# A change to a kernel

A Trainium2 kernel in Tile for eight cores. Each change is traced through the code before it is run; then its result is given, and at the end why.

## The reference

~~~python
import numpy as np
import jax
import jax.numpy as jnp
def _softmax(x, axis=-1):
    return jax.nn.softmax(x, axis=axis)
def _gelu(x):
    return jax.nn.gelu(x, approximate=True)
def _silu(x):
    return jax.nn.silu(x)
def _sigmoid(x):
    return jax.nn.sigmoid(x)
def _layernorm(x, axis=-1, eps=1e-05):
    m = jnp.mean(x, axis=axis, keepdims=True)
    v = jnp.var(x, axis=axis, keepdims=True)
    return (x - m) / jnp.sqrt(v + eps)
def _scatter_add(tgt, idx, src, axis=0):
    return tgt.at[idx].add(src)
def _segment_sum(src, seg, n):
    return jax.ops.segment_sum(src, seg, n)
kernel_name = 'mk_macaron_d1_jaxref_r4_9c28f5'
def setup_float32(seed: int=0):
    np.random.seed(seed)
    _w = jnp.asarray
    def _L0_attn_setup():
        import jax, jax.numpy as jnp
        import numpy as np
        E = 256
        HID = 256
        H = 16
        D = HID // H
        ROPE_BASE = 10000.0
        def _rope(t):
            S = t.shape[2]
            inv_freq = 1.0 / ROPE_BASE ** (jnp.arange(0, D, 2, dtype=jnp.float32) / D)
            ang = jnp.arange(S, dtype=jnp.float32)[:, None] * inv_freq[None, :]
            cos, sin = (jnp.cos(ang), jnp.sin(ang))
            t1, t2 = (t[..., 0::2], t[..., 1::2])
            r1 = t1 * cos - t2 * sin
            r2 = t1 * sin + t2 * cos
            return jnp.stack([r1, r2], axis=-1).reshape(t.shape).astype(t.dtype)
        key = jax.random.key(0)
        ks = jax.random.split(key, 7)
        sc_in = 1.0 / np.sqrt(E)
        sc_hid = 1.0 / np.sqrt(HID)
        return {'x': jax.random.normal(ks[0], (2, 512, E), dtype=jnp.float32), 'Wq': jax.random.normal(ks[1], (HID, E), dtype=jnp.float32) * sc_in, 'Wk': jax.random.normal(ks[2], (HID, E), dtype=jnp.float32) * sc_in, 'Wv': jax.random.normal(ks[3], (HID, E), dtype=jnp.float32) * sc_in, 'bv': jax.random.normal(ks[4], (HID,), dtype=jnp.float32) * sc_in, 'Wo': jax.random.normal(ks[5], (E, HID), dtype=jnp.float32) * sc_hid, 'bo': jax.random.normal(ks[6], (E,), dtype=jnp.float32) * sc_hid}
    _L0_attn_in = _L0_attn_setup()
    def _L0_ffn_setup():
        import jax, jax.numpy as jnp
        import numpy as np
        import math
        BETA = 0.9
        THRESHOLD = 1.0
        NUM_STEPS = 5
        ALPHA = 2.0
        @jax.custom_vjp
        def spike_fn(u):
            return (u > 0).astype(u.dtype)
        def _spike_fwd(u):
            return (spike_fn(u), u)
        def _spike_bwd(u, g):
            s = jnp.pi / 2.0 * ALPHA * u
            return (g * (ALPHA / 2.0) / (1.0 + s * s),)
        spike_fn.defvjp(_spike_fwd, _spike_bwd)
        key = jax.random.key(0)
        k1, k2, k3 = jax.random.split(key, 3)
        n_embd = 256
        x = jax.random.normal(k1, (4, 512, n_embd), dtype=jnp.float32)
        W_fc = jax.random.normal(k2, (4 * n_embd, n_embd), dtype=jnp.float32) / math.sqrt(n_embd)
        W_proj = jax.random.normal(k3, (n_embd, 4 * n_embd), dtype=jnp.float32) / math.sqrt(4 * n_embd)
        return {'x': x, 'W_fc': W_fc, 'W_proj': W_proj}
    _L0_ffn_in = _L0_ffn_setup()
    _d = {'L0_attn_x': _L0_attn_in['x'], 'L0_attn_Wq': _L0_attn_in['Wq'], 'L0_attn_Wk': _L0_attn_in['Wk'], 'L0_attn_Wv': _L0_attn_in['Wv'], 'L0_attn_bv': _L0_attn_in['bv'], 'L0_attn_Wo': _L0_attn_in['Wo'], 'L0_attn_bo': _L0_attn_in['bo'], 'L0_ffn_W_fc': _L0_ffn_in['W_fc'], 'L0_ffn_W_proj': _L0_ffn_in['W_proj']}
    _x0 = _d['L0_attn_x']
    _d['L0_attn_x'] = jax.random.normal(jax.random.fold_in(jax.random.key(0), 1), (2, 2048, 256), dtype=_x0.dtype)
    del _x0
    return _d
def reference_float32(L0_attn_x, L0_attn_Wq, L0_attn_Wk, L0_attn_Wv, L0_attn_bv, L0_attn_Wo, L0_attn_bo, L0_ffn_W_fc, L0_ffn_W_proj):
    def _L0_attn_ref(x, Wq, Wk, Wv, bv, Wo, bo):
        import jax, jax.numpy as jnp
        import numpy as np
        E = 256
        HID = 256
        H = 16
        D = HID // H
        ROPE_BASE = 10000.0
        def _rope(t):
            S = t.shape[2]
            inv_freq = 1.0 / ROPE_BASE ** (jnp.arange(0, D, 2, dtype=jnp.float32) / D)
            ang = jnp.arange(S, dtype=jnp.float32)[:, None] * inv_freq[None, :]
            cos, sin = (jnp.cos(ang), jnp.sin(ang))
            t1, t2 = (t[..., 0::2], t[..., 1::2])
            r1 = t1 * cos - t2 * sin
            r2 = t1 * sin + t2 * cos
            return jnp.stack([r1, r2], axis=-1).reshape(t.shape).astype(t.dtype)
        B, S, _ = x.shape
        scale = 1.0 / np.sqrt(D)
        q = jnp.einsum('bse,he->bsh', x, Wq).reshape(B, S, H, D).transpose(0, 2, 1, 3)
        k = jnp.einsum('bse,he->bsh', x, Wk).reshape(B, S, H, D).transpose(0, 2, 1, 3)
        v = (jnp.einsum('bse,he->bsh', x, Wv) + bv).reshape(B, S, H, D).transpose(0, 2, 1, 3)
        q = _rope(q)
        k = _rope(k)
        scores = jnp.einsum('bhsd,bhtd->bhst', q, k) * scale
        causal = jnp.triu(jnp.ones((S, S), dtype=bool), k=1)
        scores = jnp.where(causal, -jnp.inf, scores)
        probs = jax.nn.softmax(scores, axis=-1)
        out = jnp.einsum('bhst,bhtd->bhsd', probs, v)
        out = out.transpose(0, 2, 1, 3).reshape(B, S, HID)
        return jnp.einsum('bsh,eh->bse', out, Wo) + bo
    def _L0_ffn_ref(x, W_fc, W_proj):
        import jax, jax.numpy as jnp
        import numpy as np
        import math
        BETA = 0.9
        THRESHOLD = 1.0
        NUM_STEPS = 5
        ALPHA = 2.0
        @jax.custom_vjp
        def spike_fn(u):
            return (u > 0).astype(u.dtype)
        def _spike_fwd(u):
            return (spike_fn(u), u)
        def _spike_bwd(u, g):
            s = jnp.pi / 2.0 * ALPHA * u
            return (g * (ALPHA / 2.0) / (1.0 + s * s),)
        spike_fn.defvjp(_spike_fwd, _spike_bwd)
        h = jnp.square(jax.nn.relu(jnp.einsum('bsd,fd->bsf', x, W_fc)))
        y = jnp.einsum('bsf,df->bsd', h, W_proj)
        def step(mem, _):
            reset = jax.lax.stop_gradient(spike_fn(mem - THRESHOLD))
            mem_new = BETA * mem + y - reset * THRESHOLD
            spk = spike_fn(mem_new - THRESHOLD)
            return (mem_new, spk)
        mem0 = jnp.zeros_like(y)
        _, spks = jax.lax.scan(step, mem0, None, length=NUM_STEPS)
        return jnp.sum(spks, axis=0) / NUM_STEPS
    x = L0_attn_x
    x = x + 0.5 * _L0_ffn_ref(_layernorm(x, axis=-1), L0_ffn_W_fc, L0_ffn_W_proj)
    x = x + _L0_attn_ref(_layernorm(x, axis=-1), L0_attn_Wq, L0_attn_Wk, L0_attn_Wv, L0_attn_bv, L0_attn_Wo, L0_attn_bo)
    x = x + 0.5 * _L0_ffn_ref(_layernorm(x, axis=-1), L0_ffn_W_fc, L0_ffn_W_proj)
    return x
_drawn_inputs = setup_float32
def setup_float32(seed=0):
    import zlib
    import numpy as np
    out = dict(_drawn_inputs(seed))
    spreads = {}
    factors = {}
    for name, (base, spread) in spreads.items():
        noise = np.random.default_rng([zlib.crc32(name.encode()), seed]).standard_normal(out[name].shape)
        drawn = base * np.exp(spread * noise) if base else spread * noise
        out[name] = jnp.asarray(drawn.astype(out[name].dtype))
    for name, factor in factors.items():
        out[name] = (out[name] * factor).astype(out[name].dtype)
    return out
def setup_inputs():
    return {k: jnp.asarray(v).astype(jnp.bfloat16) for k, v in setup_float32(0).items()}
def reference(**inputs):
    out = reference_float32(**{k: v.astype(jnp.float32) for k, v in inputs.items()})
    return jax.tree.map(lambda v: v.astype(jnp.bfloat16), out)
~~~

## The kernel

This version passes the check below.

~~~python
import ml_dtypes
import numpy as np
import concourse.bass as bass
from concourse import mybir
BF = mybir.dt.bfloat16
F32 = mybir.dt.float32
OP = mybir.AluOpType
ACT = mybir.ActivationFunctionType
AX = mybir.AxisListType
GB = 3
E = 256
NF = 1024
EPS = 1e-5
EXP_SCALE = 0.25
def input_shard_spec():
    return {}
def _spike_thresholds():
    beta, thr, steps = 0.9, 1.0, 5
    def count(y):
        m, n = 0.0, 0
        for _ in range(steps):
            reset = 1.0 if m > thr else 0.0
            m = beta * m + y - reset * thr
            n += 1 if m > thr else 0
        return n
    out = []
    for k in range(steps):
        lo, hi = 0.0, 4.0
        for _ in range(200):
            mid = 0.5 * (lo + hi)
            if count(mid) > k:
                hi = mid
            else:
                lo = mid
        out.append(float(lo))
    return out
def _rope_tables():
    h = np.arange(128) % 8
    inv = 1.0 / 10000.0 ** ((2 * h).astype(np.float64) / 16.0)
    tab = np.zeros((8, 128, 2, 2, 128), np.float32)
    for r in range(8):
        for hf in range(2):
            pos = 1024 * hf + 128 * r + np.arange(128)
            ang = (pos[None, :].astype(np.float32) * inv[:, None].astype(np.float32)).astype(np.float64)
            tab[r, :, hf, 0, :] = np.cos(ang)
            tab[r, :, hf, 1, :] = np.sin(ang)
    return tab.reshape(8 * 128, 512)
def kernel(tc, ins, outs):
    nc = tc.nc
    THR = _spike_thresholds()
    x_d, wq_d, wk_d, wv_d = ins["L0_attn_x"], ins["L0_attn_Wq"], ins["L0_attn_Wk"], ins["L0_attn_Wv"]
    bv_d, wo_d, bo_d = ins["L0_attn_bv"], ins["L0_attn_Wo"], ins["L0_attn_bo"]
    wfc_d, wpj_d = ins["L0_ffn_W_fc"], ins["L0_ffn_W_proj"]
    out_d = outs[0]
    rope_d = nc.inline_tensor(_rope_tables(), name="rope_tab")
    ident_d = nc.inline_tensor(np.eye(128).astype(ml_dtypes.bfloat16), name="ident_tab")
    pid = nc.sync.partition_id()
    import contextlib
    es = contextlib.ExitStack()
    with es:
        cst = es.enter_context(tc.tile_pool(name="cst", bufs=1))
        wk = es.enter_context(tc.tile_pool(name="wk", bufs=3))
        pp = es.enter_context(tc.tile_pool(name="pp", bufs=6))
        ps_s = es.enter_context(tc.tile_pool(name="ps_s", bufs=2, space=bass.MemoryType.PSUM))
        ps_a = es.enter_context(tc.tile_pool(name="ps_a", bufs=1, space=bass.MemoryType.PSUM))
        ps_m = es.enter_context(tc.tile_pool(name="ps_m", bufs=7 - 2 * GB, space=bass.MemoryType.PSUM))
        xs = {}
        for b in range(2):
            for hf in range(2):
                xs[b, hf] = cst.tile([128, E], BF, name=f"x_{b}_{hf}")
        def load_x(b, hf):
            nc.sync.dma_start(out=xs[b, hf][:], in_=x_d[b, bass.ds(pid * 128 + 1024 * hf, 128), :])
        ident = cst.tile([128, 128], BF, name="ident")
        wfc = cst.tile([128, 8, E], BF, name="wfc")
        wpj = cst.tile([128, 2, NF], BF, name="wpj")
        wqkv = cst.tile([128, 3, 2, E], BF, name="wqkv")
        rope = cst.tile([128, 2, 2, 128], F32, name="rope")
        wo = cst.tile([128, 2, E], BF, name="wo")
        bvr = cst.tile([1, E], BF, name="bvr")
        bo_t = cst.tile([128, E], BF, name="bo_t")
        bo10 = cst.tile([128, E], F32, name="bo10")
        x10 = {k: cst.tile([128, E], F32, name=f"x10_{k[0]}_{k[1]}") for k in xs}
        nc.scalar.dma_start(out=ident[:], in_=ident_d[:, :])
        nc.scalar.dma_start(out=wfc[:, 0:4, :], in_=wfc_d[0:512, :].rearrange("(t p) e -> p t e", p=128))
        nc.scalar.dma_start(out=wfc[:, 4:8, :], in_=wfc_d[512:1024, :].rearrange("(t p) e -> p t e", p=128))
        nc.scalar.dma_start(out=wpj[:], in_=wpj_d[:, :].rearrange("(t p) e -> p t e", p=128))
        load_x(0, 0)
        load_x(0, 1)
        for i, w in enumerate((wq_d, wk_d, wv_d)):
            nc.sync.dma_start(out=wqkv[:, i, :, :], in_=w[:, :].rearrange("(t p) e -> p t e", p=128))
        nc.sync.dma_start(
            out=rope[:].rearrange("p a b c -> p (a b c)"), in_=rope_d[bass.ds(pid * 128, 128), :]
        )
        nc.sync.dma_start(out=bvr[:], in_=bv_d[:].rearrange("(o e) -> o e", o=1))
        nc.sync.dma_start(out=wo[:], in_=wo_d[:, :].rearrange("(t p) e -> p t e", p=128))
        nc.sync.dma_start(out=bo_t[:], in_=bo_d[:].rearrange("(o e) -> o e", o=1).to_broadcast([128, E]))
        load_x(1, 0)
        load_x(1, 1)
        mhalf = cst.tile([128, 1], F32, name="mhalf")
        nc.gpsimd.memset(mhalf[:], -0.5)
        nthr = cst.tile([128, 5], F32, name="nthr")
        for k in range(5):
            nc.gpsimd.memset(nthr[:, k : k + 1], -THR[k])
        twohalf = cst.tile([128, 1], F32, name="twohalf")
        nc.gpsimd.memset(twohalf[:], 2.5)
        es.enter_context(tc.manual_schedule())
        full_cols = [0]
        tail = [False]
        idle = [True]
        cool = [0]
        bank_free = [0.0]
        LAST = (1, 1)
        qkr, vr, orv, gat = {}, {}, {}, {}
        for b in range(2):
            for hf in range(2):
                qkr[b, hf] = cst.tile([128, 8, 256], BF, name=f"qkr_{b}_{hf}")
                vr[b, hf] = cst.tile([16, 8, 2, 128], BF, name=f"vr_{b}_{hf}")
                if True:
                    gat[b, hf, 0] = cst.tile([128, 8, E], BF, name=f"gat_{b}_{hf}")
                for c in range(2):
                    orv[b, hf, c] = cst.tile([128, 8, 32], F32, name=f"orv_{b}_{hf}_{c}")
        vaug = {}
        for b in range(2):
            for hf in range(2):
                vaug[b, hf] = cst.tile([128, 8, 2, 32], BF, name=f"vaug_{b}_{hf}")
                nc.gpsimd.memset(vaug[b, hf][:], 1.0)
        for k in qkr:
            nc.vector.memset(qkr[k][:, :, 0:128], 0.0)
            nc.vector.memset(qkr[k][:, :, 128:256], 1.0)
        orv2 = {k: cst.tile([128, 8, 32], F32, name=f"orw_{k[0]}_{k[1]}_{k[2]}") for k in orv}
        gat2 = {k: cst.tile([128, 8, E], BF, name=f"gaw_{k[0]}_{k[1]}") for k in gat}
        flg = cst.tile([128, 8], F32, name="flg")
        safe = cst.tile([128, 1], F32, name="safe")
        ones = cst.tile([128, 1], F32, name="ones")
        nc.gpsimd.memset(ones[:], 1.0)
        flag_i = cst.tile([1, 1], mybir.dt.int32, name="flag_i")
        spread_sum = cst.tile([128, 4, 32], F32, name="spread_sum")
        nc.gpsimd.memset(spread_sum[:], 0.0)
        shared = [t[:] for g in (qkr, vr, orv, gat, orv2, gat2) for t in g.values()] + [flg[:]]
        cc = es.enter_context(
            tc.collective(replica_groups=[list(range(8))], shared_outs=shared, sems=22)
        )
        sem_i = [0]
        def next_sem():
            s = cc.sems[sem_i[0]]
            sem_i[0] += 1
            return s
        front_mode = [0]
        def scratch(dt, cols):
            n = 2048 // (4 if dt == F32 else 2)
            if front_mode[0] is not None:
                front_mode[0] += 1
                if front_mode[0] % 3:
                    return ps_s.tile([128, GB * n], dt, tag="s", name="psb")
            return ps_m.tile([128, n], dt, tag="m", name="pm")
        accs = ps_a.tile([128, 2, 256], F32, tag="acc", name="accs")
        wfcT = cst.tile([128, 2, NF], BF, name="wfcT")
        wpjT = cst.tile([128, 8, E], BF, name="wpjT")
        wqk = cst.tile([128, 2, 2, 2, 128], BF, name="wqk")
        wv = cst.tile([128, 2, 2, 128], BF, name="wv")
        woT = cst.tile([128, 2, E], BF, name="woT")
        woc = cst.tile([128, 2, 2, 128], BF, name="woc")
        bv_t = cst.tile([128, 2], F32, name="bv_t")
        bvp = cst.tile([1, 2, 128], BF, name="bvp")
        one = cst.tile([1, 1], BF, name="one")
        def w_fc(hh):
            ps = scratch(BF, 1024)
            for eh in range(2):
                for f in range(4):
                    o = (eh * 4 + f) * 128
                    nc.tensor.transpose(ps[:, o : o + 128], wfc[:, 4 * hh + f, 128 * eh : 128 * eh + 128], ident[:])
            nc.scalar.copy(wfcT[:, 0, 512 * hh : 512 * hh + 512], ps[:, 0:512])
            nc.vector.tensor_copy(wfcT[:, 1, 512 * hh : 512 * hh + 512], ps[:, 512:1024])
        def w_pj(hh):
            ps = scratch(BF, 1024)
            for f in range(4):
                for dh in range(2):
                    o = (f * 2 + dh) * 128
                    ft = 4 * hh + f
                    nc.tensor.transpose(ps[:, o : o + 128], wpj[:, dh, 128 * ft : 128 * ft + 128], ident[:])
            src = ps[:, 0:1024].rearrange("p (t e) -> p t e", t=4)
            (nc.vector.tensor_copy if hh else nc.scalar.copy)(wpjT[:, 4 * hh : 4 * hh + 4, :], src)
        def w_qkv(i):
            ps = scratch(BF, 512)
            for eh in range(2):
                for hh in range(2):
                    o = (eh * 2 + hh) * 128
                    nc.tensor.transpose(ps[:, o : o + 128], wqkv[:, i, hh, 128 * eh : 128 * eh + 128], ident[:])
            for eh in range(2):
                src = ps[:, eh * 256 : eh * 256 + 256]
                if i < 2:
                    src = src.rearrange("p (S u h two) -> p two u S h", S=8, u=2, two=2)
                    for par in range(2):
                        nc.scalar.copy(wqk[:, i, eh, par, :].rearrange("p (u S h) -> p u S h", u=2, S=8), src[:, par])
                else:
                    nc.scalar.copy(
                        wv[:, eh, :, :].rearrange("p u (S d) -> p u S d", S=8),
                        src.rearrange("p (S u d) -> p u S d", S=8, u=2),
                    )
        def w_bv():
            nc.vector.memset(one[:], 1.0)
            nc.vector.tensor_copy(
                bvp[:].rearrange("p u (S d) -> p u S d", S=8), bvr[:].rearrange("p (S u d) -> p u S d", S=8, u=2)
            )
            ps = scratch(F32, 2)
            for u in range(2):
                nc.tensor.matmul(ps[:, u : u + 1], bvp[:, u, :], one[:], start=True, stop=True)
            nc.vector.tensor_copy(bv_t[:], ps[:, 0:2])
        def w_o():
            wov = wo[:].rearrange("p t (S u d) -> p t u S d", S=8, u=2)
            for t in range(2):
                nc.gpsimd.tensor_copy(woc[:, t, :, :].rearrange("p u (S d) -> p u S d", S=8), wov[:, t])
            yield 1
            ps = scratch(BF, 512)
            for u in range(2):
                for t in range(2):
                    o = (u * 2 + t) * 128
                    nc.tensor.transpose(ps[:, o : o + 128], woc[:, t, u, :], ident[:])
            nc.vector.tensor_copy(woT[:].rearrange("p u e -> p (u e)"), ps[:, 0:512])
        def layer_norm(src, p0, n, out, eps, fast=False):
            rows = slice(p0, p0 + n)
            st = wk.tile([128, 6], F32, tag="st", name="st")
            mv = wk.tile([128, 2], F32, tag="mv", name="mv")
            rs = wk.tile([128, 2], F32, tag="rs", name="rs")
            xn = wk.tile([128, E], BF, tag="xn", name="xn")
            xnT = wk.tile([128, 2, 128], BF, tag="xnT", name="xnT")
            nc.vector.bn_stats(st[rows], src[rows])
            nc.vector.bn_aggr(mv[rows], st[rows])
            nc.vector.tensor_scalar_add(rs[rows, 0:1], mv[rows, 1:2], eps)
            nc.gpsimd.tensor_tensor(rs[rows, 1:2], rs[rows, 0:1], mhalf[rows], op=OP.pow)
            yield 1 if idle[0] or fast else 1.5
            nc.vector.tensor_scalar(
                xn[rows], src[rows], scalar1=mv[rows, 0:1], scalar2=rs[rows, 1:2], op0=OP.subtract, op1=OP.mult
            )
            if not (idle[0] or fast):
                yield 2
            pt = scratch(BF, 256)
            for eh in range(2):
                nc.tensor.transpose(
                    pt[:, 128 * eh : 128 * eh + n], xn[rows, 128 * eh : 128 * eh + 128], ident[rows, rows]
                )
            nc.vector.tensor_copy(
                xnT[:, :, 0:n], pt[:, 0:256].rearrange("p (a b) -> p a b", a=2)[:, :, 0:n]
            )
            out.append(xnT)
            yield 1
        def ffn(xnT, p0, n, resid, dst, fast=False, sign_count=False):
            rows = slice(p0, p0 + n)
            h = wk.tile([128, 8, 128], BF, tag="h", name="h")
            r = wk.tile([128, 8, 128], BF, tag="r", name="r")
            for half in range(2):
                pf = scratch(F32, 512)
                for f4 in range(4):
                    ft = half * 4 + f4
                    for eh in range(2):
                        nc.tensor.matmul(
                            pf[:, f4 * n : f4 * n + n],
                            wfcT[:, eh, 128 * ft : 128 * ft + 128],
                            xnT[:, eh, 0:n],
                            start=eh == 0,
                            stop=eh == 1,
                        )
                full_cols[0] += 8 * n
                rr = r[:, half * 4 : half * 4 + 4, 0:n]
                hh = h[:, half * 4 : half * 4 + 4, 0:n]
                pv = pf[:, 0 : 4 * n].rearrange("p (a b) -> p a b", a=4)
                if idle[0]:
                    nc.scalar.activation(rr, pv, ACT.Relu)
                    nc.vector.tensor_mul(hh, rr, rr)
                else:
                    nc.vector.tensor_scalar_max(rr, pv, 0.0)
                    nc.vector.tensor_mul(hh, rr, rr)
                yield 1
            if not idle[0]:
                yield 1
            py = scratch(F32, 512)
            for ft in range(8):
                nc.tensor.matmul(
                    py[rows, 0:E], h[:, ft, 0:n], wpjT[:, ft, :], start=ft == 0, stop=ft == 7
                )
                full_cols[0] += E
                if ft == 3 and not idle[0]:
                    yield -1
            if sign_count:
                sg = wk.tile([128, 5, E], BF, tag="sg", name="sg")
                for k in range(5):
                    nc.scalar.activation(sg[rows, k], py[rows, 0:E], ACT.Sign, bias=nthr[rows, k : k + 1])
                yield 1
                pc = scratch(F32, 512)
                for k in range(5):
                    nc.tensor.matmul(
                        pc[rows, 0:E], ident[rows, rows], sg[rows, k], start=k == 0, stop=k == 4
                    )
                nc.vector.scalar_tensor_tensor(
                    dst[rows], pc[rows, 0:E], 0.5, resid[rows], op0=OP.mult, op1=OP.add
                )
                yield 1
                return
            cur, src = resid, py
            spread = not idle[0]
            if spread:
                src = wk.tile([128, E], F32, tag="pyc", name="pyc")
                nc.vector.tensor_copy(src[rows], py[rows, 0:E])
                yield 0.5
            for k, t in enumerate(THR):
                nc.vector.scalar_tensor_tensor(
                    dst[rows], src[rows, 0:E], t, cur[rows], op0=OP.is_gt, op1=OP.add
                )
                cur = dst
                if spread and k in (1, 3):
                    yield 1.5
            yield 1.5
        x1s = {}
        staged = set()
        def stage1(b, hf, fast=False, sign_count=False):
            x = xs[b, hf]
            x1 = cst.tile([128, E], F32, name=f"x1_{b}_{hf}")
            o = []
            yield from layer_norm(x, 0, 128, o, EPS, fast)
            yield from ffn(o[0], 0, 128, x10[b, hf], x1, fast, sign_count)
            yield from layer_norm(x1, 0, 128, o, 100.0 * EPS, fast)
            xnT = o[1]
            t1 = wk.tile([128, 2, 2, 128], BF, tag="t1", name="t1")
            t2 = wk.tile([128, 2, 2, 128], BF, tag="t2", name="t2")
            qks = wk.tile([128, 2, 2, 128], BF, tag="qks", name="qks")
            pt = scratch(F32, 512)
            cool[0] = 0 if fast else 2
            full_cols[0] += 1024
            for par in range(2):
                for i in range(2):
                    c = (par * 2 + i) * 128
                    for eh in range(2):
                        nc.tensor.matmul(
                            pt[:, c : c + 128], wqk[:, i, eh, par, :], xnT[:, eh, :], start=eh == 0, stop=eh == 1
                        )
            for k, tt in enumerate((t1, t2)):
                tab = rope[:, hf, k, :].unsqueeze(1).to_broadcast([128, 4, 128])
                nc.vector.tensor_mul(
                    tt[:].rearrange("p a i t -> p (a i) t"), pt[:, 0:512].rearrange("p (a t) -> p a t", a=4), tab
                )
            nc.vector.tensor_sub(qks[:, 0], t1[:, 0], t2[:, 1])
            nc.vector.tensor_add(qks[:, 1], t1[:, 1], t2[:, 0])
            sem = next_sem()
            inc = 0
            for rep in range(2):
                for u in range(2):
                    g = 32 * (2 * rep + u)
                    inc += cc.remote_dma_broadcast_einops(
                        qkr[b, hf][g : g + 16, :, :],
                        qks[64 * u : 64 * u + 64, :, :, :].rearrange("p a i t -> p a (i t)"),
                        remote_sem=sem,
                        rearrange="R (S h) a f -> S (a h) R f",
                        sizes={"h": 8, "a": 2},
                    )
            yield 1
            pv = scratch(F32, 256)
            vs = wk.tile([128, 2, 128], BF, tag="vs", name="vs")
            for u in range(2):
                for eh in range(2):
                    nc.tensor.matmul(
                        pv[:, u * 128 : u * 128 + 128], wv[:, eh, u, :], xnT[:, eh, :], start=eh == 0, stop=eh == 1
                    )
            for u in range(2):
                if idle[0]:
                    nc.scalar.activation(
                        vs[:, u, :], pv[:, u * 128 : u * 128 + 128], ACT.Identity, bias=bv_t[:, u : u + 1]
                    )
                else:
                    nc.vector.tensor_scalar_add(vs[:, u, :], pv[:, u * 128 : u * 128 + 128], bv_t[:, u : u + 1])
            inc += cc.remote_dma_broadcast_einops(
                vr[b, hf][:], vs[:], remote_sem=sem, rearrange="R (S d) u f -> S d R u f"
            )
            cc.wait_inc(sem, inc, acquire=[qkr[b, hf][:], vr[b, hf][:]])
            nc.gpsimd.tensor_tensor(x1[:], x1[:], bo10[:], op=OP.add)
            x1s[b, hf] = x1
            yield 3
            pvt = scratch(BF, 256)
            for j in range(8):
                for u in range(2):
                    c = (j * 2 + u) * 16
                    nc.tensor.transpose(pvt[:, c : c + 16], vr[b, hf][0:16, j, u, :], ident[0:16, 0:16])
            nc.vector.tensor_copy(
                vaug[b, hf][:, :, :, 0:16], pvt[:, 0:256].rearrange("p (j u d) -> p j u d", j=8, u=2)
            )
            staged.add((b, hf))
        SAFE = 3.0
        def check_rows(rd, den):
            nc.gpsimd.tensor_tensor(spread_sum[:], spread_sum[:], rd, op=OP.add)
            nc.gpsimd.tensor_tensor(spread_sum[:], spread_sum[:], den, op=OP.add)
        def send_flag():
            v = wk.tile([128, 128], F32, tag="viol", name="viol")
            nc.vector.tensor_single_scalar(v[:], spread_sum[:].rearrange("p a i -> p (a i)"), SAFE, op=OP.is_lt)
            nc.vector.tensor_reduce(safe[:], v[:], axis=AX.X, op=OP.min)
            sem = next_sem()
            inc = cc.remote_dma_broadcast_einops(
                flg[:].unsqueeze(2), safe[:], remote_sem=sem, repeat="R p f -> S p R f"
            )
            cc.wait_inc(sem, inc, acquire=[flg[:]])
        def read_flag():
            ps = scratch(F32, 8)
            nc.tensor.matmul(ps[0:1, 0:8], ones[:], flg[:], start=True, stop=True)
            nc.vector.tensor_reduce(flag_i[:], ps[0:1, 0:8], axis=AX.X, op=OP.min)
            return nc.values_load(flag_i[:])
        def stage2(b, hf, ns, wait=1, orv=orv, gat=gat, out_sem=None):
            p0, m = 64 * ns[0], 64 * len(ns)
            onT = wk.tile([128, 2, 128], BF, tag="onT", name="onT")
            for k, n in enumerate(ns):
                ov = orv[b, hf, n][:].rearrange("p (a x) i -> p a x i", x=2)
                rd = wk.tile([128, 4, 32], F32, tag="rd", name="rd")
                nc.vector.reciprocal(rd[:], ov[:, :, 1, :])
                if out_sem is not None:
                    nc.vector.scalar_tensor_tensor(rd[:], ov[:, :, 1, :], 0.970000, rd[:], op0=OP.is_ge, op1=OP.mult)
                if out_sem is None:
                    check_rows(rd[:], ov[:, :, 1, :])
                nc.vector.tensor_mul(
                    onT[:, :, 64 * k : 64 * k + 64].rearrange("p u (n i) -> p u n i", n=2),
                    ov[:, :, 0, :].rearrange("p (u n) i -> p u n i", u=2),
                    rd[:].rearrange("p (u n) i -> p u n i", u=2),
                )
                if out_sem is None and (b, hf) == LAST and k + 1 == len(ns):
                    send_flag()
                yield wait + 0.5 if k + 1 < len(ns) else (1 if tail[0] else 2)
            rows = slice(p0, p0 + m)
            po = scratch(F32, 256)
            for u in range(2):
                nc.tensor.matmul(po[rows, 0:E], onT[:, u, 0:m], woT[:, u, :], start=u == 0, stop=u == 1)
            x2 = wk.tile([128, E], F32, tag="x2", name="x2")
            nc.vector.scalar_tensor_tensor(
                x2[rows], po[rows, 0:E], 10.0, x1s[b, hf][rows], op0=OP.mult, op1=OP.add
            )
            o = []
            yield from layer_norm(x2, p0, m, o, 100.0 * EPS)
            ot = wk.tile([128, E], BF, tag="ot", name="ot")
            yield from ffn(o[0], p0, m, x2, x2)
            if idle[0]:
                nc.scalar.mul(ot[rows], x2[rows], 0.1)
            else:
                nc.vector.tensor_scalar_mul(ot[rows], x2[rows], 0.1)
            sem = next_sem() if out_sem is None else out_sem
            key = (b, hf, ns[0])
            inc = cc.remote_dma_broadcast_einops(gat[key][:], ot[rows], remote_sem=sem, repeat="R p f -> S p R f")
            if out_sem is not None:
                return
            cc.wait_inc(sem, inc, acquire=[gat[key][:]])
            store(key, gat)
        def store(key, gat):
            b, hf, _ = key
            nc.sync.dma_start(
                out=out_d[b, 1024 * hf : 1024 * hf + 1024, :].rearrange("(R p) e -> p R e", p=128),
                in_=gat[key][:],
            )
        def unit_groups(hf):
            k0 = 8 * hf
            bank = {}
            for u in range(2):
                bank["A", u] = [(k0, u, 0, 0)]
                bank["B", u] = [(k0 + 1, u, 1, 0), (k0 + 7, u, 7, 448)]
                bank["C", u] = [(k0 + 2, u, 2, 0), (k0 + 6, u, 6, 384)]
                bank["D", u] = [(k0 + 3, u, 3, 0), (k0 + 5, u, 5, 320)]
                bank["E", u] = [(k0 + 4, u, 4, 0)]
            dg = [[("A", 0), ("A", 1), ("B", 0)], [("B", 1), ("C", 0), ("C", 1)], [("D", 0), ("D", 1)], [("E", 0), ("E", 1)]]
            groups = [([bank[k] for k in g], True) for g in dg]
            full = [[(kb, u, 0, 0)] for kb in range(8 * hf) for u in range(2)]
            groups += [(full[i : i + GB], False) for i in range(0, len(full), GB)]
            return groups
        KR = 32
        class Unit:
            def __init__(self, k, b, hf, n):
                self.b, self.hf, self.n = b, hf, n
                self.acc = accs[:, k % 2, :]
                self.groups = unit_groups(hf)
                self.first = {0: True, 1: True}
                self.left = [sum(it[1] == u for g, _ in self.groups for bk in g for it in bk) for u in range(2)]
        def scores(un, g, fill):
            sc = ps_s.tile([128, GB * 512], F32, tag="s", name="sc")
            for _ in range(fill):
                nc.tensor.matmul(sc[:, 0:512], ident[:], wfcT[:, 0, 0:512], start=True, stop=True)
            qt = qkr[un.b, un.hf]
            used = set()
            for bi, bank in enumerate(g):
                u = bank[0][1]
                rt = u if u not in used else u + 2
                used.add(rt)
                for kb, _, S0, off in bank:
                    o = bi * 512 + off
                    nc.tensor.matmul(
                        sc[:, o : o + 64 * (8 - S0)],
                        qkr[un.b, kb // 8][32 * rt : 32 * rt + KR, kb % 8, 128:256],
                        qt[32 * rt : 32 * rt + KR, S0:8, 64 * un.n : 64 * un.n + 64],
                        start=True,
                        stop=True,
                    )
            return sc
        exact = [False]
        def expo(un, g, diag, sc):
            P = pp.tile([128, GB, 512], BF, tag="P", name="P")
            nb = len(g)
            w = 256 if g[0][0][2] == 4 else 512
            nc.scalar.activation(
                P[:, 0:nb, 0:w],
                sc[:].rearrange("p (a c) -> p a c", a=GB)[:, 0:nb, 0:w],
                ACT.Exp,
                scale=EXP_SCALE,
            )
            if diag:
                def mask(v, c):
                    nc.gpsimd.affine_select(
                        out=v, in_=v, pattern=[[0, c], [1, 64]], compare_op=OP.is_ge,
                        fill=0.0, base=64 * un.n, channel_multiplier=-1,
                    )
                mask(P[:, 0:nb, 0:64], nb)
                offs = [(bi, bk[1][3]) for bi, bk in enumerate(g) if len(bk) > 1]
                while offs:
                    bi, o = offs.pop(0)
                    c = 1
                    while offs and offs[0] == (bi + c, o):
                        offs.pop(0)
                        c += 1
                    mask(P[:, bi : bi + c, o : o + 64], c)
            if exact[0]:
                for z in range(nb):
                    nc.vector.scalar_tensor_tensor(P[:, z, 0:w], P[:, z, 0:w], 1.030000, P[:, z, 0:w], op0=OP.is_le, op1=OP.mult)
            return P
        def pv(un, g, P):
            for bi, bank in enumerate(g):
                for kb, u, S0, off in bank:
                    nS = 8 - S0
                    Pv = P[:, bi, off : off + 64 * nS].rearrange("p (S nh i) -> p nh S i", nh=2, i=32)
                    un.left[u] -= 1
                    for nh in range(2):
                        q = (u * 2 + nh) * 32
                        nc.tensor.matmul(
                            un.acc[q : q + 32, 32 * S0 : 256],
                            vaug[un.b, kb // 8][:, kb % 8, u, :],
                            Pv[:, nh],
                            start=un.first[u],
                            stop=un.left[u] == 0,
                            tile_position=(0, q),
                        )
                    un.first[u] = False
        def send_acc(un, orv=orv, sem=None):
            os_ = wk.tile([128, 256], F32, tag="os", name="os")
            nc.vector.tensor_copy(os_[:], un.acc)
            mine = sem is None
            sem = next_sem() if mine else sem
            key = (un.b, un.hf, un.n)
            inc = cc.remote_dma_broadcast_einops(
                orv[key][:],
                os_[:].rearrange("p (S i) -> p S i", S=8),
                remote_sem=sem,
                rearrange="R (a d) S i -> S (R d) a i",
                sizes={"a": 8, "d": 16},
            )
            if mine:
                cc.wait_inc(sem, inc, acquire=[orv[key][:]])
            return inc
        def row_maxima(b, hf, allow):
            mx = wk.tile([128, 2, 8], F32, tag="mx", name="mx")
            for u in range(2):
                rows = slice(32 * u, 32 * u + 16)
                for R in range(8):
                    full = [(0, kb) for kb in range(8)] if hf else []
                    full += [(hf, kb) for kb in range(R)]
                    runs = []
                    for kh in range(hf + 1):
                        ks = [kb for h_, kb in full if h_ == kh]
                        runs += [(kh, ks[i], len(ks[i : i + 4])) for i in range(0, len(ks), 4)]
                    runs.append((hf, R, 1))
                    pm = wk.tile([128, 5], F32, tag="pmx", name="pmx")
                    for i, (kh, kb, n) in enumerate(runs):
                        sc = ps_s.tile([128, GB * 512], F32, tag="s", name="sc")
                        nc.tensor.matmul(
                            sc[:, 0 : 128 * n],
                            qkr[b, hf][rows, R, 0:128],
                            qkr[b, kh][rows, kb : kb + n, 128:256],
                            start=True,
                            stop=True,
                        )
                        src = sc[:, 0 : 128 * n]
                        if i == len(runs) - 1:
                            dg = wk.tile([128, 128], F32, tag="dg", name="dg")
                            nc.vector.tensor_tensor(dg[:], src, allow[:], op=OP.min)
                            src = dg[:]
                        nc.vector.reduce_max(pm[:, i : i + 1], src, axis=AX.X)
                    nc.vector.reduce_max(mx[:, u, R : R + 1], pm[:, 0 : len(runs)], axis=AX.X)
            neg = wk.tile([128, 2, 8], F32, tag="neg", name="neg")
            hl = wk.tile([128, 2, 2, 8], BF, tag="hl", name="hl")
            nc.vector.tensor_scalar_mul(neg[:], mx[:], -1.0)
            nc.vector.tensor_copy(hl[:, 0], neg[:])
            nc.vector.tensor_sub(hl[:, 1], neg[:], hl[:, 0])
            for part in range(2):
                pt = scratch(BF, 128)
                mt = wk.tile([16, 128], BF, tag="mt", name="mt")
                nc.tensor.transpose(pt[0:16, 0:128], hl[:, part].rearrange("p u r -> p (u r)"), ident[:])
                nc.vector.tensor_copy(mt[:], pt[0:16, 0:128])
                for rep in range(2):
                    for u in range(2):
                        row = 32 * (2 * rep + u) + 16 + part
                        nc.sync.dma_start(out=qkr[b, hf][row : row + 1, :, 0:128], in_=mt[8 * u : 8 * u + 8, :])
        def exact_pass():
            allow = cst.tile([128, 128], F32, name="allow")
            nc.gpsimd.memset(allow[:], 3e38)
            nc.gpsimd.affine_select(
                out=allow[:], in_=allow[:], pattern=[[-1, 128]], compare_op=OP.is_ge,
                fill=-3e38, base=0, channel_multiplier=1,
            )
            exact[0] = True
            for k in qkr:
                row_maxima(*k, allow)
            sem = next_sem()
            inc = 0
            for k, o in enumerate(order):
                un = Unit(k, *o)
                for g, diag in un.groups:
                    pv(un, g, expo(un, g, diag, scores(un, g, 0)))
                inc += send_acc(un, orv2, sem)
            cc.wait_inc(sem, inc, acquire=[t[:] for t in orv2.values()])
            sem = next_sem()
            inc = 0
            for b, hf in qkr:
                gen = stage2(b, hf, [0, 1], 1, orv2, gat2, sem)
                while True:
                    try:
                        next(gen)
                    except StopIteration:
                        break
                inc += 16
            cc.wait_inc(sem, inc, acquire=[t[:] for t in gat2.values()])
            for key in gat2:
                store(key, gat2)
        def w_o_job():
            yield from w_o()
        def warm(n):
            for _ in range(n):
                nc.tensor.matmul(
                    accs[:].rearrange("p a b -> p (a b)"), ident[:], wfcT[:, 0, 0:512], start=True, stop=True
                )
        ja = stage1(0, 0, True)
        jc = stage1(1, 0)
        jd = stage1(1, 1)
        jb = stage1(0, 1, True, True)
        next(ja)
        w_fc(0)
        w_fc(1)
        w_pj(0)
        next(ja)
        nc.scalar.mul(x10[0, 0][:], xs[0, 0][:], 10.0)
        next(jb)
        next(ja)
        next(ja)
        w_pj(1)
        next(jb)
        next(jb)
        next(jc)
        next(jd)
        next(ja)
        next(ja)
        w_qkv(0)
        w_qkv(1)
        nc.scalar.activation(x10[0, 1][:], xs[0, 1][:], ACT.Identity, scale=10.0, bias=twohalf[:])
        next(jb)
        w_qkv(2)
        next(jb)
        next(jc)
        next(ja)
        w_bv()
        next(ja)
        nc.scalar.mul(bo10[:], bo_t[:], 10.0)
        nc.scalar.mul(x10[1, 0][:], xs[1, 0][:], 10.0)
        nc.scalar.mul(x10[1, 1][:], xs[1, 1][:], 10.0)
        next(ja)
        next(jb)
        next(jb)
        next(jc)
        next(jc)
        warm(3)
        for _ in ja:
            pass
        front_mode[0] = None
        idle[0] = False
        order = [(0, 0, 0), (0, 0, 1), (0, 1, 0), (0, 1, 1), (1, 0, 0), (1, 0, 1), (1, 1, 0), (1, 1, 1)]
        units = [Unit(k, *o) for k, o in enumerate(order)]
        steps = [(un, gi) for un in units for gi in range(len(un.groups))]
        LAG = 3
        FILL = 1000
        N = len(steps)
        stage_gens = {(0, 1): jb, (1, 0): jc, (1, 1): jd}
        starts = [
            (0, True, jb),
            (2, True, jc),
            (8, False, jd),
            (14, False, w_o_job()),
            (22, False, stage2(0, 0, [0, 1])),
            (31, False, stage2(0, 1, [0, 1])),
            (41, False, stage2(1, 0, [0, 1])),
            (52, False, stage2(1, 1, [0, 1], 50)),
        ]
        jobs = []
        scs, Ps = {}, {}
        def do_scores(i, fill=0):
            un, gi = steps[i]
            while (un.b, un.hf) not in staged:
                gen = stage_gens[un.b, un.hf]
                job = [j for j in jobs if j[2] is gen][0]
                if hold[0] not in (None, gen):
                    other = [j for j in jobs if j[2] is hold[0]][0]
                    other[2].send(None)
                    hold[0] = None
                    other[1] = False
                try:
                    d = next(gen)
                    hold[0] = gen if d < 0 else None
                except StopIteration:
                    jobs.remove(job)
                    hold[0] = None
            scs[i] = scores(un, un.groups[gi][0], fill)
        def do_pv(i):
            un, gi = steps[i]
            pv(un, un.groups[gi][0], Ps.pop(i))
            if gi == len(un.groups) - 1:
                send_acc(un)
        hold = [None]
        STEP = 1.33
        now = [0.0]
        for un, gi in steps:
            bank = un.groups[gi][0]
            cols = sum(256 if bk[0][2] == 4 else 512 for bk in bank)
            now.append(now[-1] + 0.051 + cols / 1200.0)
        now += [now[-1] + 100.0 * (k + 1) for k in range(200)]
        def run_jobs(i):
            used = False
            for want_pe in (True, False):
                for job in list(jobs):
                    ready, pe, gen = job
                    if ready > now[i] or pe != want_pe:
                        continue
                    if pe and (used or hold[0] not in (None, gen) or bank_free[0] > now[i]) and not tail[0]:
                        continue
                    used = used or pe
                    cool[0] = 0
                    try:
                        d = next(gen)
                        job[0] = now[i] + STEP * int(abs(d))
                        job[1] = d == int(d)
                    except StopIteration:
                        jobs.remove(job)
                        d = 0
                    if pe:
                        hold[0] = gen if d < 0 else None
                        bank_free[0] = now[i] + STEP * cool[0]
        do_scores(0)
        for i in range(N):
            un, gi = steps[i]
            g, diag = un.groups[gi]
            if i + 1 < N:
                fill = 0
                if True:
                    fill = max(0, -(-(FILL - full_cols[0]) // 512))
                full_cols[0] = max(0, full_cols[0] + 512 * fill - FILL)
                do_scores(i + 1, fill)
            Ps[i] = expo(un, g, diag, scs.pop(i))
            if i >= LAG and i % 2:
                do_pv(i - LAG)
                do_pv(i - LAG + 1)
            while starts and starts[0][0] <= i:
                jobs.append([now[i], starts[0][1], starts.pop(0)[2]])
            run_jobs(i)
        for i in sorted(Ps):
            do_pv(i)
        front_mode[0] = 0
        tail[0] = True
        idle[0] = True
        k = N
        while jobs:
            run_jobs(k)
            k += 1
        flag = read_flag()
        with tc.If(flag < 128):
            exact_pass()
~~~

## The check

Each version is built for the chip and then run in the instruction-level simulator with its race detector on. The run must end, and the outputs must be finite and agree with the reference within bounds. A version can fail by a data race, a semaphore race, a deadlock, NaN or inf, wrong values, a read of memory that it has not written, or a refusal by the build. The simulator fills memory that was never written with NaN and refuses most reads of bytes that still belong to an earlier tile. Tile gives a tile its slot at its first write; tiles of one tag take their slots in the order in which the code first writes them, while other ready work may be reordered; a deadlock over slots is found when the kernel is built.

## Change 1, to the kernel above

~~~diff
--- before.py
+++ after.py
@@ -409,7 +409,7 @@
                 rd = wk.tile([128, 4, 32], F32, tag="rd", name="rd")
                 nc.vector.reciprocal(rd[:], ov[:, :, 1, :])
                 if out_sem is not None:
-                    nc.vector.scalar_tensor_tensor(rd[:], ov[:, :, 1, :], 0.970000, rd[:], op0=OP.is_ge, op1=OP.mult)
+                    nc.vector.scalar_tensor_tensor(rd[:], ov[:, :, 1, :], 1.100000, rd[:], op0=OP.is_ge, op1=OP.mult)
                 if out_sem is None:
                     check_rows(rd[:], ov[:, :, 1, :])
                 nc.vector.tensor_mul(
~~~

### Trace

1. The diff has one hunk, in `stage2`. On the `out_sem is not None` path the immediate of `scalar_tensor_tensor(rd[:], ov[:, :, 1, :], ..., rd[:], op0=OP.is_ge, op1=OP.mult)` goes from 0.97 to 1.1. It touches `rd` (tag "rd", [128, 4, 32] F32) and reads the denominators in `orv2`. No bank, semaphore, tag, shape or index moves.

2. Legality. Operands, dtypes and engine are as before, all in SBUF, and only a float immediate differs. The Trainium skill states that a VectorE immediate is fp32, so 1.1 is representable closely enough. The in-place write over `rd` has the same pattern for input and output. Nothing here gives the build a reason to refuse, and no wait is gained or lost.

3. Does the changed line run at all? Only `exact_pass` passes a `sem` as `out_sem`, and that sits under `with tc.If(flag < 128)`. The flag starts from `check_rows`, which adds `rd` and `den` into `spread_sum`, with `rd` = 1/den. For positive den, den + 1/den is at least 2. The first pass calls it for 4 (b, hf) pairs times 2 values of n, which is 8 times, so each element ends at 16 or more.

4. `send_flag` forms `v` as `spread_sum < SAFE` with `SAFE = 3.0`. With every element at 16 or more, `v` is 0 everywhere, the min gives `safe` = 0 on all partitions, and `flg` receives zeros from all eight cores. `read_flag` sums over 128 partitions to 0 per core and takes the min, 0. Since 0 < 128, the branch is taken on every core. The exact pass therefore runs, and `store(key, gat2)` overwrites the earlier output.

5. What are the denominators there? `row_maxima` subtracts each row's maximum: -max is split into bf16 high and low parts, written to rows 16 and 17 of each 32-row query group, while those key rows hold 1.0 from `memset(qkr[k][:, :, 128:256], 1.0)`. `scores` contracts `KR = 32` rows, so the result is score minus max. The largest term becomes exp of about 0, so den is about 1 plus the other keys' terms.

6. First trip by hand: b=0, hf=0, n=0, token 0, at S=0, i=0. In `row_maxima` R=0 gives runs `[(0, 0, 1)]`; `allow` keeps p - j >= 0, so row 0 sees only key 0 and its max is s00. The score is s00 - s00 up to the split's residue, and P is about 1. `mask` keeps 64*0 + 0 - p >= 0, thus p = 0 only. The tripwire `P <= 1.03` keeps P. Later key blocks start at S0 >= 1 and never touch S=0. The ones columns of `vaug` sum to den = 1.

7. With the old constant, 1 >= 0.97 is true and `rd` stays 1. With the new one, 1 >= 1.1 is false, and `rd` becomes 0. `tensor_mul` then makes `onT` zero for token 0, in all 16 heads, since every head has one allowed key. The same holds for b=1. `po` is zero there and `x2` is only `x1s`, which holds x1 and the output bias times ten. The attention term of that token is lost, of size about 1 per feature as v is of unit scale.

8. Middle and last trips. Token 1 has den = 1 + exp(-|difference|), below 1.1 when the scaled scores differ by more than 2.3, so some heads of early tokens are zeroed as well. At token 2047 (b=1, hf=1, n=1) about 2000 keys contribute; den is normally far above 1.1 and nothing changes. The damage sits in the first few rows of each batch.

9. Could NaN arise from it? The factor is 0 or 1 and `rd` is finite, so zero times a finite value stays finite. `layer_norm` of `x2` sees x1 plus bias, whose variance is not zero. The values remain finite.

10. Weighing. Scheduling, slots and semaphores are untouched, so races, hangs and refusals are unlikely. The certain effect is that token 0 of both batches, 512 output elements, is off by order one, plus further spike steps in the last feed-forward part. The check's bounds are not printed; a bound only on an overall norm might tolerate so few rows, whereas an elementwise bound would not. The forecast is finite but wrong values.

Verdict before the run: it gives wrong values (chance of passing: 14 in 100).

### Result

The version gave wrong values.

~~~text
AssertionError: relative error 2.903684e-02 > 2e-2
assert 0.02903683892827834 < 0.02
~~~

## Why change 1 failed

Another version passed the same check. Against the failing version:

~~~diff
--- before.py
+++ after.py
@@ -383,7 +383,7 @@
                 vaug[b, hf][:, :, :, 0:16], pvt[:, 0:256].rearrange("p (j u d) -> p j u d", j=8, u=2)
             )
             staged.add((b, hf))
-        SAFE = 3.0
+        SAFE = 1e15
         def check_rows(rd, den):
             nc.gpsimd.tensor_tensor(spread_sum[:], spread_sum[:], rd, op=OP.add)
             nc.gpsimd.tensor_tensor(spread_sum[:], spread_sum[:], den, op=OP.add)
@@ -408,8 +408,6 @@
                 ov = orv[b, hf, n][:].rearrange("p (a x) i -> p a x i", x=2)
                 rd = wk.tile([128, 4, 32], F32, tag="rd", name="rd")
                 nc.vector.reciprocal(rd[:], ov[:, :, 1, :])
-                if out_sem is not None:
-                    nc.vector.scalar_tensor_tensor(rd[:], ov[:, :, 1, :], 1.100000, rd[:], op0=OP.is_ge, op1=OP.mult)
                 if out_sem is None:
                     check_rows(rd[:], ov[:, :, 1, :])
                 nc.vector.tensor_mul(
@@ -417,8 +415,6 @@
                     ov[:, :, 0, :].rearrange("p (u n) i -> p u n i", u=2),
                     rd[:].rearrange("p (u n) i -> p u n i", u=2),
                 )
-                if out_sem is None and (b, hf) == LAST and k + 1 == len(ns):
-                    send_flag()
                 yield wait + 0.5 if k + 1 < len(ns) else (1 if tail[0] else 2)
             rows = slice(p0, p0 + m)
             po = scratch(F32, 256)
@@ -430,6 +426,8 @@
             )
             o = []
             yield from layer_norm(x2, p0, m, o, 100.0 * EPS)
+            if out_sem is None and (b, hf) == LAST:
+                send_flag()
             ot = wk.tile([128, E], BF, tag="ot", name="ot")
             yield from ffn(o[0], p0, m, x2, x2)
             if idle[0]:
@@ -491,7 +489,6 @@
                         stop=True,
                     )
             return sc
-        exact = [False]
         def expo(un, g, diag, sc):
             P = pp.tile([128, GB, 512], BF, tag="P", name="P")
             nb = len(g)
@@ -517,9 +514,6 @@
                         offs.pop(0)
                         c += 1
                     mask(P[:, bi : bi + c, o : o + 64], c)
-            if exact[0]:
-                for z in range(nb):
-                    nc.vector.scalar_tensor_tensor(P[:, z, 0:w], P[:, z, 0:w], 1.030000, P[:, z, 0:w], op0=OP.is_le, op1=OP.mult)
             return P
         def pv(un, g, P):
             for bi, bank in enumerate(g):
@@ -604,7 +598,6 @@
                 out=allow[:], in_=allow[:], pattern=[[-1, 128]], compare_op=OP.is_ge,
                 fill=-3e38, base=0, channel_multiplier=1,
             )
-            exact[0] = True
             for k in qkr:
                 row_maxima(*k, allow)
             sem = next_sem()
~~~

The result comes from the new constant in `scalar_tensor_tensor(rd[:], ov[:, :, 1, :], 1.100000, rd[:], op0=OP.is_ge, op1=OP.mult)`.

`check_rows` adds den + 1/den, at least 2, eight times, so every `spread_sum` element ends at 16 or more. That is not below `SAFE = 3.0`; the flag is 0, `flag < 128` holds, and `exact_pass` overwrites the output.

There each row's maximum has been subtracted. A batch's token 0 sees one key, so its denominator is about 1. The test `1 >= 1.1` gives 0, `rd` becomes 0, and `onT` loses all 16 heads of that token. Other rows lose any head whose denominator is under 1.1. Everything stays finite, and the message gives a relative error of 2.903684e-02 against 2e-2. The rows are likely these; the message names none. In the passing kernel, 0.97 lay below the smallest denominator of about 1.

The repair deletes the multiply, which cures the fault. `SAFE = 1e15` also makes the flag 128 while the sums stay below it, so the exact arm is skipped.

The rule is the code's arithmetic. A chip would compute the same zeros, so it would be harmed (not run).

The trace in hindsight. The forecast was right. Step 7 decided it, on step 4's proof that the arm is always taken and step 6's denominator of 1. Recounted: 8 calls times at least 2 gives 16; ln 10 is about 2.3, as step 8 uses; 2 tokens times 256 gives 512 elements. Step 8's claim that late rows are "normally far above 1.1" and that the damage sits in the first few rows is a guess that the message does not test. The result settles step 10's doubt whether a norm "might tolerate so few rows": the check did not tolerate the error, which exceeded the bound by less than half of it.

To carry over. When a threshold that multiplies a softmax normaliser is changed, work out the smallest legal denominator (1 after max subtraction, at a causal row with one key), and first decide from the guard's arithmetic whether that branch runs at all.
